# A change to a kernel

A Trainium2 kernel in raw Bass. Each change is traced through the code before it is run; then its result is given, and at the end why.

## The inputs

The reference program's inputs, by name, type and shape:

~~~text
x: float32 [3125, 128]
src: int32 [100000]
dst: int32 [100000]
L0_gnn_Wl0: float32 [128, 256]
L0_gnn_bl0: float32 [256]
L0_gnn_Wr0: float32 [128, 256]
L0_gnn_Wl1: float32 [256, 128]
L0_gnn_bl1: float32 [128]
L0_gnn_Wr1: float32 [256, 128]
L0_gnn_scale0: float32 []
L0_gnn_scale1: float32 []
L1_gnn_in_W: float32 [128, 128]
L1_gnn_in_b: float32 [128]
L1_gnn_dn_W: float32 [3, 128, 128]
L1_gnn_dn_b: float32 [3, 128]
L1_gnn_dn_g: float32 [3, 128]
L1_gnn_dn_beta: float32 [3, 128]
L1_gnn_pool_w: float32 [3, 128]
L1_gnn_bot_W: float32 [128, 128]
L1_gnn_bot_b: float32 [128]
L1_gnn_up_W: float32 [3, 256, 128]
L1_gnn_up_b: float32 [3, 128]
L1_gnn_up_g: float32 [3, 128]
L1_gnn_up_beta: float32 [3, 128]
L1_gnn_out_W: float32 [128, 128]
L1_gnn_out_b: float32 [128]
~~~

## The kernel

This version passes the check below. Parts that the changes do not touch are left out, as marked.

~~~python
from contextlib import ExitStack
import concourse.bass as bass
from concourse import mybir
ALU = mybir.AluOpType
ACT = mybir.ActivationFunctionType
AX = mybir.AxisListType
F32 = mybir.dt.float32
F16 = mybir.dt.float16
BF16 = mybir.dt.bfloat16
FP8 = mybir.dt.float8e4
I32 = mybir.dt.int32
U32 = mybir.dt.uint32
P = 128
NODES, FEAT, EDGES = 3125, 128, 100000
TILES = -(-NODES // P)
TAIL = NODES - (TILES - 1) * P
PAD = TILES * P
BLOCKS = 7
BLOCK = 448
COLS = BLOCKS * BLOCK
assert NODES <= COLS <= PAD
WIN = 8
WINDOWS = COLS // WIN
SLOTS = 384
CHUNKS = SLOTS // P
GRAIN = 32
# ... lines 27 to 35 stand in the diff
SUMS = [("agg", 0), ("agg", 1), ("agg", 2), ("deg", 0), ("agg", 3), ("agg", 4), ("deg", 1), ("agg", 5), ("deg", 2),
        ("agg", 6), ("deg", 3)] + [("agg", u) for u in range(7, 12)]
LEVEL_NODES = (NODES, NODES // 2, NODES // 4, NODES // 8)
CONVS = (("in", 0, 0, 1, None), ("dn", 0, 1, 1, 0), ("dn", 1, 2, 1, 1), ("dn", 2, 3, 1, 2), ("bot", 3, 4, 1, None),
         ("up", 2, 5, 2, 0), ("up", 1, 7, 2, 1), ("up", 0, 9, 2, 2), ("out", 0, 11, 1, None))
W_SLOTS = 12
POOLED = (2, 3, 4)
UNSCALED = (1, 5)
FIRST_UNIT = 3
V_IN_B, V_DN_B, V_DN_G, V_DN_BETA, V_POOL, V_BOT_B, V_UP_B, V_UP_G, V_UP_BETA, V_OUT_B = 0, 1, 4, 7, 10, 13, 14, 17, 20, 23
V_ROWS = 24
UNIT_SCALE = 8192.0
RSQRT_MAGIC = 1597463007.0
GROUPS4 = [(t, min(4, TILES - t)) for t in range(0, TILES, 4)]
# ... lines 50 to 57 left out
def gnn_kernel(nc, a, out):
    with ExitStack() as ctx:
        def sb(name, shape, dt):
            return ctx.enter_context(nc.sbuf_tensor(name, shape, dt))
        def sem(name):
            return ctx.enter_context(nc.semaphore(name))
        def dram(name, shape, dt):
            return nc.dram_tensor(name, shape, dt, kind="Internal").ap()
        last_row = dram("last_row", (EDGES // GRAIN,), F32)
        src_table = dram("src_table", (ROWS, SLOTS), I32)
        dst_table = dram("dst_table", (ROWS, SLOTS), I32)
# ... lines 69 to 71 left out
        adj = sb("adj", [P, TILES * PAD], FP8)
        region1 = sb("region1", [P, 6400], F32)
        region2 = sb("region2", [P, 6400], F32)
        region3 = sb("region3", [P, 6400], F32)
        ident = sb("ident", [P, P], F32)
        iota_lo = sb("iota_lo", [P, P], BF16)
# ... lines 78 to 83 stand in the diff
        minus15 = sb("minus15", [P, 1], F32)
        excess = sb("excess", [P, WINDOWS // 2], F32)
        parts = sb("parts", [P, 6400], F32)
        nodebuf = sb("nodebuf", [P, PAD], F32)
        weights = sb("weights", [P, W_SLOTS, P], F32)
        scales = sb("scales", [P, 2], F32)
        vec_rows = sb("vec_rows", [V_ROWS, P], F32)
        vecs = sb("vecs", [P, V_ROWS], F32)
        ones = sb("ones", [P, P], F32)
        bounds = sb("bounds", [P, W_SLOTS], F32)
        fit = sb("fit", [P, 9], F32)
        unfit = sb("unfit", [P, 9], F32)
        bn = sb("bn", [P, 8], F32)
# ... lines 97 to 100 left out
        pool_norm = sb("pool_norm", [P, 3], F32)
        steps_iota = sb("steps_iota", [P, 4, FAN], F32)
        search = sb("search", [P, 64], F32)
# ... lines 104 to 125 left out
        h0t, agg0t = region2[:, 0:PAD], region2[:, PAD:2 * PAD]
        parts0 = parts[:, 0:3200].bitcast(F16).rearrange("p (t k f) -> p t k f", t=TILES, k=2)
        parts1 = parts[:, :].bitcast(F16).rearrange("p (t k f) -> p t k f", t=TILES, k=2)
        squares = parts[:, 3200:6400]
        out0 = region1[:, :].rearrange("p (t f) -> p t f", t=TILES)
        h1t = region2[:, :].rearrange("p (m n) -> p m n", m=2)
        agg1t = region1[:, :].rearrange("p (m n) -> p m n", m=2)
        squares1 = parts[:, :].rearrange("p (m n) -> p m n", m=2)
        junk0 = parts[:, 3200:6400].bitcast(BF16).rearrange("p (t f) -> p t f", t=TILES)
        junk1 = region3[:, 0:3200].bitcast(BF16).rearrange("p (t f) -> p t f", t=TILES)
        junk2 = parts[:, 0:1600].bitcast(BF16).rearrange("p (t f) -> p t f", t=TILES)
        proj_tmp = region3[:, 6400 - 512:6400].rearrange("p (r f) -> p r f", r=2)
        out1 = region3[:, 0:PAD]
        nodes_t = region2[:, 0:PAD]
        agg_t = region2[:, PAD:2 * PAD]
        skip_t = region1[:, 0:PAD]
# ... lines 142 to 147 stand in the diff
        last_all = region1[:, 1024:1024 + EDGES // GRAIN]
        compared = region2[:, 0:EDGES // GRAIN]
        edge_src = region2[:, 3200:3200 + GROUPS * SLOTS].bitcast(I32).rearrange("p (g s) -> p g s", g=GROUPS)
        edge_dst = region2[:, 4800:4800 + GROUPS * SLOTS].bitcast(I32).rearrange("p (g s) -> p g s", g=GROUPS)
        work = [region1[:, 4352 + SLOTS * k:4352 + SLOTS * (k + 1)] for k in range(4)]
        lo_rows = region2[:, 0:GROUPS * SLOTS].rearrange("p (g s) -> p g s", g=GROUPS)
        key_rows = region2[:, 1600:1600 + GROUPS * SLOTS].rearrange("p (g s) -> p g s", g=GROUPS)
# ... lines 155 to 163 stand in the diff
        table_in = sem("table_in")
        last_picked = sem("last_picked")
        last_out = sem("last_out")
        last_back = sem("last_back")
        pool_step = sem("pool_step")
        consts_ready = sem("consts_ready")
        rows_known = sem("rows_known")
        gathered = [sem(f"gathered{g}") for g in range(GROUPS)]
        keyed = sem("keyed")
        turned = sem("turned")
        by_edge_ready = sem("by_edge_ready")
        dve_step = sem("dve_step")
        hot_ready = sem("hot_ready")
# ... lines 177 to 182 stand in the diff
        pads_zeroed = sem("pads_zeroed")
        x_in = sem("x_in")
        weights_in = sem("weights_in")
        vec_turned = sem("vec_turned")
        abs_ready = sem("abs_ready")
        bound_ready = sem("bound_ready")
        diag_ready = sem("diag_ready")
        row_ready = sem("row_ready")
# ... lines 191 to 198 left out
        h0t_ready = sem("h0t_ready")
# ... lines 200 to 208 left out
        blocks_out = sem("blocks_out")
        agg_zeroed = sem("agg_zeroed")
        sq_ready = sem("sq_ready")
# ... lines 212 to 238 left out
        weights_fit = sem("weights_fit")
# ... lines 240 to 245 left out
        flag_sums_out = sem("flag_sums_out")
# ... lines 247 to 258 left out
        N_WEIGHTS = 15
        def row_of(vector):
            return vector.rearrange("(o n) -> o n", o=1)
        def load_x(eng, signal):
            whole = (TILES - 1) * P
            eng.dma_start(nodebuf[:, 0:whole].rearrange("p (t f) -> p t f", f=FEAT),
                          a["x"][0:whole, :].rearrange("(t p) f -> p t f", p=P)).then_inc(signal, DMA)
            eng.dma_start(nodebuf[0:TAIL, whole:PAD], a["x"][whole:NODES, :]).then_inc(signal, DMA)
# ... lines 267 to 280 stand in the diff
            loaded = 0
            for i, (kind, level, slot, slots, norm) in enumerate(CONVS):
                if i == 0 or i in POOLED:
                    sp.wait_ge(dkrows_ready, level + 1)
                    sp.dma_start(dk_dram[level], dk_rows).then_inc(dk_out, DMA)
                    sp.wait_ge(dk_out, DMA * (level + 1))
                row = dk_dram[level].rearrange("(v t) p -> v (t p)", v=2)
                if i == 0 or CONVS[i - 1][1] != level:
                    if i == 0:
                        sp.wait_ge(proj_done, 2 * TILES)
                    sp.wait_ge(blocks_out, BLOCKS * (FIRST_UNIT + i))
                    sp.dma_start(d_all, row[0:1, 0:COLS].broadcast_to((P, COLS))).then_inc(db_in, DMA)
                    if level > 0:
                        sp.wait_ge(xt_ready, i)
                        sp.dma_start(k_all, row[1:2, 0:COLS].broadcast_to((P, COLS))).then_inc(kb_in, DMA)
                if kind == "up":
                    sp.wait_ge(xs_out, DMA * 3)
                    sp.wait_ge(hw_ready, len(GROUPS4) * i)
                    sp.dma_start(skip_t, xs_dram[level]).then_inc(xs_in, DMA)
                if i in (1, 2, 3):
                    sp.wait_ge(xt_ready, i + 1)
                    sp.dma_start(xs_dram[level], nodes_t).then_inc(xs_out, DMA)
            sp.wait_ge(final_ready, len(GROUPS4))
# ... lines 304 to 306 left out
            sp.dma_start(out[whole:NODES, :], nodebuf[0:TAIL, whole:PAD]).then_inc(stored, DMA)
            sp.wait_ge(stored, 2 * DMA)
        @block.gpsimd
        def _(pool):
            pool.memset(ident[:], 0.0).then_inc(pool_step, 1)
# ... lines 312 to 320 left out
            pool.memset(minus15[:], -15.0).then_inc(consts_ready, 1)
            pool.memset(ones[:], 1.0).then_inc(consts_ready, 1)
            for n, step in enumerate((4096, 256, 16, 1)):
# ... lines 324 to 327 left out
            pool.memset(adj_words[:, :, COLS // 4:PAD // 4], 0).then_inc(adj_placed, 1)
            pool.wait_ge(rows_known, 1)
            pool.wait_ge(table_in, 4 * DMA)
            for g in range(GROUPS):
                for rows, table in ((edge_src, src_table), (edge_dst, dst_table)):
# ... lines 333 to 343 stand in the diff
                pool.iota(gen_cols, pattern=[[1, COLS]], base=0, channel_multiplier=0,
                          allow_small_or_imprecise_dtypes=True).then_inc(gen_const, 1)
# ... lines 346 to 349 left out
                for ids, edges in ((gen_all_src, a["src"]), (gen_all_dst, a["dst"])):
                    pool.dma_start(ids[0:EP, :], edges.rearrange("(p c) -> p c", p=EP)).then_inc(gen_ids_in, DMA)
                pool.wait_ge(gen_ids_in, 2 * DMA)
                tables = 0
                for n, (what, which) in enumerate(SUMS):
# ... lines 355 to 376 left out
                    def self_loops(t):
                        pool.tensor_scalar(gen_hot, gen_cols, gen_nodes[:, t:t + 1], None, ALU.is_equal).then_inc(gen_hot_ready, 1)
                    self_loops(0)
                    with pool.Fori(0, EC) as c:
                        pool.wait_ge(gen_used, c + (n * GEN_STEPS + 1))
                        pool.wait_ge(flag_ready, 1)
                        pool.tensor_copy(gen_src[0:EP, :], gen_all_src[0:EP, bass.ds(c, 1)]).then_inc(gen_ids_ready, 1)
                        pool.tensor_copy(gen_dst_f[0:EP, :], gen_all_dst[0:EP, bass.ds(c, 1)]).then_inc(gen_ids_ready, 1)
# ... lines 385 to 395 left out
        def _(dve):
            steps = [0]
            def step(ins):
                ins.then_inc(dve_step, 1)
                steps[0] += 1
                dve.wait_ge(dve_step, steps[0])
            def rsqrt(to, of, half):
                v = nc.vector
                step(v.tensor_scalar(half.bitcast(I32), of.bitcast(I32), 1, None, ALU.logical_shift_right))
                step(v.tensor_scalar(to.bitcast(I32), half.bitcast(I32), -1.0, RSQRT_MAGIC, ALU.mult, ALU.add))
                for _ in range(4):
                    step(v.tensor_tensor(half, to, to, ALU.mult))
                    step(v.scalar_tensor_tensor(half, half, -0.5, of, ALU.mult, ALU.mult))
                    step(v.scalar_tensor_tensor(to, half, 1.5, to, ALU.add, ALU.mult))
# ... lines 410 to 415 left out
            def layernorm(src, to, junk, n):
# ... lines 417 to 424 left out
                rsqrt(inv, total, tiny[:, 11, :])
                return nc.vector.scalar_tensor_tensor(tiles(to), tiles(src), 0.0, per_node(inv), ALU.max, ALU.mult)
            def fit_powers(c0, c1, psum_cols):
                bits = bn[:, 0:1] if c1 - c0 == 1 else tiny[:, 10, 0:c1 - c0]
                f, u = fit[:, c0:c1], unfit[:, c0:c1]
                step(nc.vector.tensor_scalar(bits, psum_cols, 2.0 ** -100, None, ALU.max))
# ... lines 431 to 442 stand in the diff
                dve.wait_ge(weights_fit, fitted[0])
            dve.wait_ge(edges_in, DMA)
# ... lines 445 to 450 stand in the diff
            step(nc.vector.tensor_reduce(tiny[:, 2, :], tiles(region3[:, 0:PAD]), AX.X, ALU.add))
            norm0 = tiny[:, 3, :]
# ... lines 453 to 488 stand in the diff
                late, outside = work[2], work[3]
                loc = key_rows[:, g, :]
                nc.vector.tensor_scalar(low, edge_src[:, g, :], P - 1, None, ALU.bitwise_and)
                nc.vector.tensor_scalar(high, edge_src[:, g, :], 7, 3, ALU.logical_shift_right, ALU.logical_shift_left)
                step(nc.vector.tensor_scalar(loc, edge_dst[:, g, :], win_base[:, g:g + 1], None, ALU.subtract))
                nc.vector.tensor_copy(lo_rows[:, g, :], low)
                step(nc.vector.tensor_scalar(late, loc, float(WIN), None, ALU.is_ge))
                step(nc.vector.scalar_tensor_tensor(outside, loc, 0.0, late, ALU.is_lt, ALU.max,
                                                    accum_out=uncovered[:, g:g + 1]))
                step(nc.vector.tensor_tensor(loc, loc, high, ALU.add))
                nc.vector.scalar_tensor_tensor(loc, outside, 4096.0, loc, ALU.mult, ALU.add).then_inc(keyed, 1)
# ... lines 500 to 515 stand in the diff
                if t == 0:
                    diag = adj[:, 0:n * (PAD + P)].rearrange("p (t n) -> p t n", t=n)[:, :, 0:P]
                    one = ident[:, :].rearrange("p (o n) -> p o n", o=1).broadcast_to((P, n, P))
                else:
                    diag, one = adj[:, o:o + P], ident[:]
                nc.vector.tensor_tensor(diag, diag, one, ALU.add, saturate=False).then_inc(adj_ready, 1)
            def degrees(level):
                with dve.If(general > 0):
# ... lines 524 to 527 left out
                    for b in range(BLOCKS):
                        nc.vector.tensor_copy(gen_degrees[:, b * BLOCK:(b + 1) * BLOCK], psum[:, b, 0:BLOCK]).then_inc(gen_degrees_back, 1)
                    dve.wait_ge(gen_degrees_back, (BLOCKS + 1) * (level + 1))
# ... lines 531 to 541 left out
            def blocks_of(unit, b0, b1, take):
                for b in range(b0, b1):
                    if b in (0, 4):
                        dve.wait_ge(agg_half, 2 * unit + (1 if b == 0 else 2))
                    take(b).then_inc(blocks_out, 1)
            def first_agg(to):
                return lambda b: nc.vector.tensor_scalar(to[:, b * BLOCK:(b + 1) * BLOCK], psum[:, b, 0:BLOCK],
                                                         1.0 / UNIT_SCALE, None, ALU.mult)
            def project(layer, n, width, bias, factor, to):
                for t in range(TILES):
# ... lines 552 to 554 left out
                    step(nc.vector.tensor_tensor(tmp, psum[:, t % 4, 256:256 + width], bias[:], ALU.add))
                    nc.vector.scalar_tensor_tensor(to[:, t, :], psum[:, t % 4, 0:width], factor[:, t:t + 1], tmp,
                                                   ALU.mult, ALU.add).then_inc(proj_done, 1)
            def agg_factor(layer, norm):
# ... lines 559 to 561 left out
                inverse_norms(factor, other, total)
                step(nc.vector.tensor_scalar(factor, factor, scales[:, layer:layer + 1], None, ALU.mult))
                step(nc.vector.tensor_tensor(factor, factor, norm, ALU.mult))
# ... lines 565 to 571 stand in the diff
            step(nc.vector.tensor_scalar(search[:, 19:20], psum[:, 7, 1:2], 0.0, None, ALU.is_gt))
            nc.vector.tensor_tensor(flag[:], search[:, 18:19], search[:, 19:20], ALU.max).then_inc(flag_ready, 1)
            dve.wait_ge(flag_ready, 1)
            general = dve.value_load(flag[0:1, 0:1], min_val=0, max_val=1)
            step(nc.vector.memset(dcol[:, 0, 1, :], 1.0))
            step(nc.vector.memset(dcol[:, 0, 1, TILES - 1:TILES], 0.0))
            step(nc.vector.memset(dcol[0:TAIL, 0, 1, TILES - 1:TILES], 1.0))
# ... lines 579 to 585 stand in the diff
            dve.wait_ge(ss_ready, 1)
            inverse_norms(tiny[:, 5, :], tiny[:, 6, :], tiny[:, 8, :])
# ... lines 588 to 611 left out
            layernorm(out1, out1, region1[:, 0:PAD], 2).then_inc(h2_ready, 1)
            dve.wait_ge(h2_ready, 1)
            degrees(0)
            dve.wait_ge(h2t_ready, len(GROUPS4))
# ... lines 616 to 678 left out
            for i, (kind, level, slot, slots, norm) in enumerate(CONVS):
# ... lines 680 to 703 left out
                dve.wait_ge(blocks_out, BLOCKS * (unit + 1))
# ... lines 705 to 716 left out
                else:
                    g, beta, bias = ((V_DN_G, V_DN_BETA, V_DN_B) if kind == "dn" else (V_UP_G, V_UP_BETA, V_UP_B))
# ... lines 719 to 731 left out
                    rsqrt(gain, inv, half)
# ... lines 733 to 741 left out
            for g, (t0, n) in enumerate(GROUPS4):
                dve.wait_ge(final_turned, g + 1)
                nc.vector.tensor_tensor(nodebuf[:, t0 * P:(t0 + n) * P], nodebuf[:, t0 * P:(t0 + n) * P],
# ... lines 745 to 750 stand in the diff
                act.dma_start(vec_rows[row:row + 3, :], a["L1_gnn_" + name]).then_inc(weights_in, DMA)
            act.dma_start(vec_rows[V_BOT_B:V_BOT_B + 1, :], row_of(a["L1_gnn_bot_b"])).then_inc(weights_in, DMA)
            act.dma_start(vec_rows[V_OUT_B:V_OUT_B + 1, :], row_of(a["L1_gnn_out_b"])).then_inc(weights_in, DMA)
            act.dma_start(weights[:, 0, :], a["L1_gnn_in_W"]).then_inc(weights_in, DMA)
            act.dma_start(weights[:, 1:4, :], a["L1_gnn_dn_W"].rearrange("s k f -> k s f")).then_inc(weights_in, DMA)
# ... lines 756 to 763 stand in the diff
            nc.scalar.activation(region3[:, 0:PAD], nodebuf[:], ACT.Square).then_inc(h0_squared, 1)
            act.wait_ge(scaled0, 1)
            nc.scalar.activation(parts0[:, :, 0, :], tiles(region3[:, PAD:2 * PAD]), ACT.Copy).then_inc(hi0_ready, 1)
# ... lines 767 to 771 left out
            act.dma_start(bias0[:], row_of(a["L0_gnn_bl0"]).broadcast_to((P, 256))).then_inc(w2_ready, DMA)
            act.dma_start(bias1[:], row_of(a["L0_gnn_bl1"]).broadcast_to((P, P))).then_inc(w2_ready, DMA)
            act.dma_start(scales[:, 0:1], row_of(a["L0_gnn_scale0"]).broadcast_to((P, 1))).then_inc(w2_ready, DMA)
            act.dma_start(scales[:, 1:2], row_of(a["L0_gnn_scale1"]).broadcast_to((P, 1))).then_inc(w2_ready, DMA)
            for g in range(GROUPS):
                for k in range(2):
                    act.wait_ge(turned, 2 * g + k + 1)
                    nc.scalar.activation(by_edge[:, k, :, g * P:(g + 1) * P],
                                         psum[:, 2 * (g % 2) + k, 0:CHUNKS * P].rearrange("p (c w) -> p c w", c=CHUNKS),
                                         ACT.Copy).then_inc(by_edge_ready, 1)
# ... lines 782 to 798 stand in the diff
            nc.scalar.activation(squares, agg0t, ACT.Square).then_inc(sq_ready, 1)
            for t in range(TILES):
                act.wait_ge(proj_done, t + 1)
                last = nc.scalar.activation(junk0[:, t, :], out0[:, t, :], ACT.Square, accum_out=tiny[:, 8, t:t + 1])
            last.then_inc(ss_ready, 1)
            act.wait_ge(h1_ready, 1)
            for t in range(TILES):
                last = nc.scalar.activation(junk1[:, t, :], out0[:, t, :], ACT.Square, accum_out=tiny[:, 8, t:t + 1])
            last.then_inc(h1_squared, 1)
# ... lines 808 to 816 left out
            act.wait_ge(blocks_out, 3 * BLOCKS)
# ... lines 818 to 820 left out
            for t in range(TILES):
                act.wait_ge(proj_done, TILES + t + 1)
                last = nc.scalar.activation(junk2[:, t, :], tiles(out1)[:, t, :], ACT.Square, accum_out=tiny[:, 8, t:t + 1])
            last.then_inc(ss_ready, 1)
            act.wait_ge(centered, 2)
            nc.scalar.activation(region1[:, 0:PAD], out1, ACT.Square).then_inc(squared, 1)
# ... lines 827 to 830 left out
            for i, (kind, level, slot, slots, norm) in enumerate(CONVS):
                for t in range(TILES):
                    act.wait_ge(hw_ready, len(GROUPS4) * i + t // 4 + 1)
                    nc.scalar.activation(parts0[:, t, 0, :], psum[:, 4 + t // 4 % 4, (t % 4) * P:(t % 4 + 1) * P], ACT.Copy,
                                         scale=dcol[:, level, 0, t:t + 1]).then_inc(hi_ready, 1)
                if norm is not None:
# ... lines 837 to 839 left out
                    nc.scalar.activation(squares[:, 0:real], agg_t[:, 0:real], ACT.Square, accum_out=bn[:, 5:6]).then_inc(v_squared, 1)
# ... lines 841 to 843 left out
                    beta = (V_DN_BETA if kind == "dn" else V_UP_BETA) + norm
                    nc.scalar.activation(nodes_t[:, 0:real], agg_t[:, 0:real], ACT.Relu, bias=vecs[:, beta:beta + 1],
                                         scale=bn[:, 3:4]).then_inc(relu_done, 1)
        def input_bound(pe, i):
            _, _, slot, slots, _ = CONVS[i]
            for k in range(slots):
                last = pe.matmul(psum[:, 7, 16 + i:17 + i], abs_w[:, slot + k, :], bounds[:, slot + k:slot + k + 1],
                                 start=(k == 0), stop=(k == slots - 1))
            return last
        def fit_row(pe, n):
            pe.wait_ge(diag_ready, n + 1)
            pe.matmul(psum[:, 7, 0:P], ones[:], diag_fit, start=True, stop=True).then_inc(row_ready, 1)
        @block.tensor
        def _(pe):
# ... lines 858 to 870 stand in the diff
                    if g >= 2:
                        pe.wait_ge(by_edge_ready, 2 * (g - 2) + k + 1)
                    for c in range(CHUNKS):
                        last = pe.transpose(psum[:, 2 * (g % 2) + k, c * P:(c + 1) * P], rows[:, g, c * P:(c + 1) * P], ident[:])
                    last.then_inc(turned, 1)
            for g, (t0, n) in enumerate(GROUPS4):
                pe.wait_ge(by_edge_ready, 2 * GROUPS)
                if g >= 4:
                    pe.wait_ge(h0t_ready, g - 3)
# ... lines 880 to 893 stand in the diff
                first = n * GEN_STEPS
                def products(lhs, k_rows, begin, end):
                    for k in range(len(lhs)):
                        for b in range(BLOCKS):
                            last = pe.matmul(psum[:, b, 0:BLOCK], lhs[k], gen_hot[0:k_rows, b * BLOCK:(b + 1) * BLOCK],
                                             start=begin and k == 0, stop=end and k == len(lhs) - 1)
                    last.then_inc(gen_used, 1)
                    return last
# ... lines 902 to 910 left out
            def aggregate(unit, weight, ready, first):
                with pe.If(general > 0):
                    pe.wait_ge(blocks_out, BLOCKS * unit) if unit > 0 else None
# ... lines 914 to 917 left out
                    general_sum(SUMS.index(("agg", unit)), lambda t: [weight(t, k) for k in range(2)],
                                [gen_rows[0:EP, k * width + m:k * width + m + P] for k in range(2)])
                    pe.wait_ge(gen_used, (SUMS.index(("agg", unit)) + 1) * GEN_STEPS)
# ... lines 921 to 926 stand in the diff
                        pe.wait_ge(blocks_out, BLOCKS * (unit - 1) + (4 if half == 0 else BLOCKS))
                    for t in range(TILES):
                        if half == 0 and ready is not None:
                            pe.wait_ge(ready, first + t)
                        for k in range(2):
                            for b in range(b0, b1):
                                last = pe.matmul(psum[:, b, 0:BLOCK], weight(t, k),
                                                 adj[:, t * PAD + b * BLOCK:t * PAD + (b + 1) * BLOCK],
                                                 start=(t == 0 and k == 0), stop=(t == TILES - 1 and k == 1))
                    last.then_inc(agg_half, 1)
            def row_norms(pairs):
                for t in range(TILES):
                    for m, sq in enumerate(pairs):
                        last = pe.matmul(psum[:, 7, t:t + 1], sq[:, t * P:(t + 1) * P], ones[:, 0:1],
                                         start=(m == 0), stop=(m == len(pairs) - 1))
                last.then_inc(norm_ready, 1)
            def project(layer, sums, rows, wl, wr, width):
                for t in range(TILES):
# ... lines 945 to 947 left out
                    for col, lhs, w in ((0, sums, wl), (256, rows, wr)):
                        for k in range(len(lhs)):
                            last = pe.matmul(psum[:, t % 4, col:col + width], lhs[k][:, t * P:(t + 1) * P], w[k],
                                             start=(k == 0), stop=(k == len(lhs) - 1))
                    last.then_inc(proj_ready, 1)
            def degree_sums(level):
                pe.wait_ge(kept_ready, level + 1)
                with pe.If(general > 0):
# ... lines 956 to 959 left out
                    general_sum(n, lambda t: [gen_kept[:, t, 0:P]], [gen_rows[0:EP, 0:P]])
                    pe.wait_ge(gen_used, (n + 1) * GEN_STEPS)
                    pe.sem_inc(gen_summed, 1)
                    pe.wait_ge(gen_degrees_back, (BLOCKS + 1) * (level + 1))
                    for t in range(TILES):
                        last = pe.matmul(psum[:, 7, t:t + 1], gen_degrees[0:1, t * P:(t + 1) * P], ones[0:1, 0:1], start=True, stop=True)
                    last.then_inc(deg_ready, 1)
                with pe.Else():
                    for d in range(TILES):
                        for t in range(TILES):
                            last = pe.matmul(psum[:, 7, d:d + 1], adj[:, t * PAD + d * P:t * PAD + (d + 1) * P], kept16[:, t:t + 1],
                                             start=(t == 0), stop=(t == TILES - 1))
                    last.then_inc(deg_ready, 1)
            def turn_degrees(level):
                pe.wait_ge(dk_ready, level + 1)
                pe.transpose(psum[0:2 * TILES, 7, P:2 * P], dcol[:, level].rearrange("p v t -> p (v t)"), ident[:]).then_inc(dk_turned, 1)
            pe.wait_ge(flag_sums_in, 1)
            pe.matmul(psum[:, 7, 0:2], ones[:], search[:, 16:18], start=True, stop=True).then_inc(flag_sums_out, 1)
            pe.wait_ge(flag_ready, 1)
# ... lines 979 to 989 stand in the diff
                if g >= 4:
                    pe.wait_ge(h1t_ready, g - 3)
                for m in range(2):
                    for t in range(t0, t0 + n):
                        last = pe.transpose(psum[:, g % 4, (m * n + t - t0) * P:(m * n + t - t0 + 1) * P],
                                            out0[:, t, m * P:(m + 1) * P], ident[:])
                last.then_inc(h1_turned, 1)
# ... lines 997 to 1005 left out
            for g, (t0, n) in enumerate(GROUPS4):
                if g >= 4:
                    pe.wait_ge(h2t_ready, g - 3)
                for t in range(t0, t0 + n):
                    last = pe.transpose(psum[:, g % 4, (t - t0) * P:(t - t0 + 1) * P], out1[:, t * P:(t + 1) * P], ident[:])
                last.then_inc(h2_turned, 1)
# ... lines 1012 to 1014 left out
            for i, (kind, level, slot, slots, norm) in enumerate(CONVS):
                if i == 0:
                    pe.wait_ge(h2t_ready, len(GROUPS4))
                else:
                    pe.wait_ge(xt_ready, i)
                if i in POOLED:
# ... lines 1021 to 1023 left out
                    last.then_inc(score_ready, 1)
                    for _, steps in key_steps(level - 1):
                        for n in [FAN] * len(steps) + [1]:
                            totals += 1
                            pe.wait_ge(totals_in, totals)
                            pe.matmul(psum[:, 7, 0:n], ones[:], search[:, 16:16 + n], start=True, stop=True).then_inc(totals_out, 1)
# ... lines 1030 to 1073 left out
~~~

## The check

Each version is built for the chip and then run in the instruction-level simulator with its race detector on. The run must end, and the outputs must be finite and agree with the reference within bounds. A version can fail by a data race, a semaphore race, a deadlock, NaN or inf, wrong values, a read of memory that it has not written, or a refusal by the build. The simulator fills memory that was never written with NaN and refuses most reads of bytes that still belong to an earlier tile.

## Change 1, to the kernel above

~~~diff
--- before.py
+++ after.py
@@ -27,9 +27,12 @@
 ROWS = (EDGES - SLOTS) // GRAIN + 1
 GROUPS = 4
 KEYS = TILES * WIN
-PER_IT = 8
+PER_IT = 28
 ITS = WINDOWS // PER_IT
+PAIRS = PER_IT // 2
+STAGE = 7
 RING = 4
+POOL_CHUNKS = 2
 EP, EC = 125, 800
 DMA = 16
 GEN_STEPS = EC + TILES
@@ -78,6 +81,7 @@
         iota_key = sb("iota_key", [P, KEYS], BF16)
         win_base = sb("win_base", [P, GROUPS], F32)
         scalars = sb("scalars", [P, 2, CHUNKS, PER_IT], F32)
+        pool_scalars = sb("pool_scalars", [P, POOL_CHUNKS, PER_IT], F32)
         row_f = sb("row_f", [P, GROUPS], F32)
         row_i = sb("row_i", [P, GROUPS], U32)
         uncovered = sb("uncovered", [P, GROUPS], F32)
@@ -142,6 +146,7 @@
         d_all = region1[:, PAD:PAD + COLS]
         k_all = region3[:, 0:COLS]
         abs_w = parts[:, 3200:3200 + W_SLOTS * P].rearrange("p (s f) -> p s f", s=W_SLOTS)
+        diag_fits = parts[:, 4800:4800 + 7 * P].rearrange("p (n f) -> p n f", n=7)
         diag_fit = parts[:, 4800:4800 + P]
         dst_in = region1[0:EP, 0:EC].bitcast(I32)
         last_in = region1[0:EP, EC:EC + EC // GRAIN]
@@ -155,9 +160,9 @@
         by_edge = region1[:, 0:2 * CHUNKS * 512].rearrange("p (k c w) -> p k c w", k=2, c=CHUNKS)
         hot_lo = region3[:, 0:RING * CHUNKS * 64].bitcast(BF16).rearrange("p (r c n) -> p r c n", r=RING, c=CHUNKS)
         hot_key = region3[:, 768:768 + RING * CHUNKS * 100].bitcast(BF16).rearrange("p (r c n) -> p r c n", r=RING, c=CHUNKS)
-        stage = region3[:, 2048:2048 + 4 * 100].bitcast(FP8).rearrange("p (b t n) -> p b t n", b=4, t=TILES)
-        stage_words = region3[:, 2048:2048 + 4 * 100].bitcast(U32).rearrange("p (b t n) -> p b t n", b=4, t=TILES)
-        relu_out = region3[:, 2560:2560 + 4 * 200].bitcast(BF16).rearrange("p (b n) -> p b n", b=4)
+        stage = region3[:, 2048:2048 + 1400].bitcast(FP8).rearrange("p (s t n) -> p s t n", s=2, t=TILES)
+        stage_words = region3[:, 2048:2048 + 1400].bitcast(U32).rearrange("p (s t n) -> p s t n", s=2, t=TILES)
+        relu_out = region2[:, 3200:3200 + STAGE * 200].bitcast(BF16).rearrange("p (b n) -> p b n", b=STAGE)
         adj_words = adj[:, :].bitcast(U32).rearrange("p (t n) -> p t n", t=TILES)
         psum = ctx.enter_context(nc.psum_tensor("psum", [P, 8, 512], F32))
         edges_in = sem("edges_in")
@@ -177,6 +182,8 @@
         window_done = sem("window_done")
         bank_free = sem("bank_free")
         stage_free = sem("stage_free")
+        pool_hot = sem("pool_hot")
+        pool_scalars_ready = sem("pool_scalars_ready")
         adj_placed = sem("adj_placed")
         adj_ready = sem("adj_ready")
         scalars_ready = sem("scalars_ready")
@@ -267,14 +274,14 @@
         @block.sync
         def _(sp):
             sp.dma_start(dst_in, a["dst"].rearrange("(p c) -> p c", p=EP)).then_inc(edges_in, DMA)
+            sp.wait_ge(last_picked, 1)
+            sp.dma_start(last_row.rearrange("(p c) -> p c", p=EP), last_in).then_inc(last_out, DMA)
+            sp.wait_ge(last_out, DMA)
+            sp.dma_start(last_all, last_row.rearrange("(o c) -> o c", o=1).broadcast_to((P, EDGES // GRAIN))).then_inc(last_back, DMA)
             for table, edges in ((src_table, a["src"]), (dst_table, a["dst"])):
                 for r0, r1 in ((0, ROWS // 16 * 16), (ROWS // 16 * 16, ROWS)):
                     rows = bass.AP(edges.tensor, r0 * GRAIN, [[GRAIN, r1 - r0], [1, SLOTS]])
                     sp.dma_start(table[r0:r1, :], rows).then_inc(table_in, DMA)
-            sp.wait_ge(last_picked, 1)
-            sp.dma_start(last_row.rearrange("(p c) -> p c", p=EP), last_in).then_inc(last_out, DMA)
-            sp.wait_ge(last_out, DMA)
-            sp.dma_start(last_all, last_row.rearrange("(o c) -> o c", o=1).broadcast_to((P, EDGES // GRAIN))).then_inc(last_back, DMA)
             sp.wait_ge(parts0_ready, 1)
             sp.wait_ge(h0t_ready, len(GROUPS4))
             load_x(sp, x_again)
@@ -333,11 +340,23 @@
                     pool.indirect_dma_start(out=rows[:, g, :], out_offset=None, in_=table,
                                             in_offset=bass.IndirectOffsetOnAxis(ap=row_i[:, g:g + 1], axis=0)
                                             ).then_inc(gathered[g], DMA)
-            pool.sem_inc(stage_free, 4)
+            pool.sem_inc(stage_free, 2)
+            pool.sem_inc(pool_hot, 1)
+            pool.wait_ge(by_edge_ready, 2 * GROUPS)
             with pool.Fori(0, ITS) as it:
-                for b in range(4):
-                    pool.wait_ge(bank_free, 4 * it + (4 + b + 1))
-                    pool.tensor_copy(adj_words[:, :, bass.ds(16 * it + 4 * b, 4)], stage_words[:, b]).then_inc(stage_free, 1)
+                pool.wait_ge(pool_hot, it * PER_IT + 1)
+                pool.tensor_copy(pool_scalars[:], by_edge[:, 0, 0:POOL_CHUNKS, bass.ds(PER_IT * it, PER_IT)]).then_inc(pool_scalars_ready, 1)
+                pool.wait_ge(pool_scalars_ready, it + 1)
+                for w in range(PER_IT):
+                    pool.wait_ge(window_done, it * PER_IT + (w + 1))
+                    pool.wait_ge(table_in, 4 * DMA)
+                    for c in range(POOL_CHUNKS):
+                        last = pool.tensor_scalar(hot_lo[:, w % RING, c, :], iota_lo[:], pool_scalars[:, c, w:w + 1], None, ALU.is_equal)
+                    last.then_inc(pool_hot, 1)
+                    if w in (2 * STAGE + 3, PER_IT - 1):
+                        k = 0 if w < PER_IT - 1 else 1
+                        pool.wait_ge(bank_free, it * PAIRS + (STAGE + STAGE * (k + 1)))
+                        pool.tensor_copy(adj_words[:, :, bass.ds(it * (2 * PER_IT) + k * PER_IT, PER_IT)], stage_words[:, k]).then_inc(stage_free, 1)
             pool.wait_ge(flag_ready, 1)
             general = pool.value_load(flag[0:1, 0:1], min_val=0, max_val=1)
             with pool.If(general > 0):
@@ -431,12 +450,11 @@
                 step(nc.vector.tensor_scalar(bits.bitcast(I32), bits.bitcast(I32), 0x7F800000, None, ALU.bitwise_and))
                 step(nc.vector.tensor_scalar(f.bitcast(I32), bits.bitcast(I32), -1.0, float(268 << 23), ALU.mult, ALU.add))
                 step(nc.vector.tensor_scalar(u.bitcast(I32), f.bitcast(I32), -1.0, float(254 << 23), ALU.mult, ALU.add))
-            fitted = [0]
             def fit_weights(i):
                 _, _, slot, slots, _ = CONVS[i]
                 fitted[0] += 1
                 nc.vector.tensor_scalar(diag_fit, ident[:], fit[:, i:i + 1], None, ALU.mult).then_inc(diag_ready, 1)
-                dve.wait_ge(row_ready, fitted[0])
+                dve.wait_ge(row_ready, fitted[0] - len(fixed) + 1)
                 w = weights[:, slot:slot + slots, :]
                 row = psum[:, 7:8, 0:P].broadcast_to((P, slots, P))
                 nc.vector.tensor_tensor(w, w, row, ALU.mult).then_inc(weights_fit, 1)
@@ -445,6 +463,11 @@
             nc.vector.tensor_copy(last_in, dst_in.rearrange("p (c k) -> p c k", k=GRAIN)[:, :, GRAIN - 1]).then_inc(last_picked, 1)
             nc.vector.memset(nodebuf[:, PAD - P:PAD], 0.0).then_inc(pads_zeroed, 1)
             dve.wait_ge(consts_ready, 11)
+            dve.wait_ge(last_back, DMA)
+            for g in range(GROUPS):
+                step(nc.vector.tensor_scalar(compared, last_all, win_base[:, g:g + 1], 0.0, ALU.is_lt, ALU.add,
+                                             accum_out=row_f[:, g:g + 1]))
+            nc.vector.tensor_scalar(row_i[:], row_f[:], float(ROWS - 1), None, ALU.min).then_inc(rows_known, 1)
             dve.wait_ge(x_in, 2 * DMA)
             layernorm(nodebuf[:], nodebuf[:], region3[:, 0:PAD], 1).then_inc(h0_ready, 1)
             dve.wait_ge(h0_squared, 1)
@@ -453,36 +476,9 @@
             inverse_norms(tiny[:, 4, :], norm0, tiny[:, 2, :])
             step(nc.vector.tensor_scalar(tiny[:, 4, :], tiny[:, 4, :], UNIT_SCALE, None, ALU.mult))
             nc.vector.tensor_tensor(tiles(region3[:, PAD:2 * PAD]), tiles(nodebuf[:]), per_node(tiny[:, 4, :]), ALU.mult).then_inc(scaled0, 1)
-            dve.wait_ge(vec_turned, 1)
-            step(nc.vector.tensor_copy(vecs[:], psum[:, 7, 0:V_ROWS]))
-            step(nc.vector.tensor_tensor(search[:, 0:3], vecs[:, V_POOL:V_POOL + 3], vecs[:, V_POOL:V_POOL + 3], ALU.mult))
-            magnitude = search[:, 16:16 + V_ROWS]
-            step(nc.vector.tensor_scalar(magnitude.bitcast(I32), vecs[:].bitcast(I32), 0x7FFFFFFF, None, ALU.bitwise_and))
-            step(nc.vector.memset(bounds[:], 1.0))
-            step(nc.vector.memset(bounds[:, 0:1], 11.4))
-            for slot, g, beta in [(2 + k, V_DN_G + k, V_DN_BETA + k) for k in range(3)] + \
-                                 [(6 + 2 * k, V_DN_G + 2 - k, V_DN_BETA + 2 - k) for k in range(3)] + \
-                                 [(7 + 2 * k, V_UP_G + k, V_UP_BETA + k) for k in range(2)] + [(11, V_UP_G + 2, V_UP_BETA + 2)]:
-                step(nc.vector.scalar_tensor_tensor(bounds[:, slot:slot + 1], magnitude[:, g:g + 1], 56.0, magnitude[:, beta:beta + 1],
-                                                    ALU.mult, ALU.add))
-            dve.wait_ge(weights_in, N_WEIGHTS * DMA)
-            nc.vector.tensor_scalar(abs_w.bitcast(I32), weights[:].bitcast(I32), 0x7FFFFFFF, None, ALU.bitwise_and).then_inc(abs_ready, 1)
-            dve.wait_ge(bound_ready, 1)
-            step(nc.vector.tensor_scalar(pool_norm[:], psum[:, 7, 32:35], 1e-30, None, ALU.max))
-            step(nc.vector.tensor_copy(search[:, 4:7], pool_norm[:]))
-            rsqrt(pool_norm[:], search[:, 4:7], search[:, 8:11])
-            fit_powers(0, 9, psum[:, 7, 16:25])
-            for i in range(len(CONVS)):
-                if i not in UNSCALED:
-                    fit_weights(i)
             dve.wait_ge(hi0_ready, 1)
             nc.vector.tensor_tensor(parts0[:, :, 1, :], tiles(region3[:, PAD:2 * PAD]), parts0[:, :, 0, :], ALU.subtract).then_inc(parts0_ready, 1)
             dve.wait_ge(parts0_ready, 1)
-            dve.wait_ge(last_back, DMA)
-            for g in range(GROUPS):
-                step(nc.vector.tensor_scalar(compared, last_all, win_base[:, g:g + 1], 0.0, ALU.is_lt, ALU.add,
-                                             accum_out=row_f[:, g:g + 1]))
-            nc.vector.tensor_scalar(row_i[:], row_f[:], float(ROWS - 1), None, ALU.min).then_inc(rows_known, 1)
             for g in range(GROUPS):
                 dve.wait_ge(gathered[g], 2 * DMA)
                 low, high = work[0].bitcast(I32), work[1].bitcast(I32)
@@ -500,16 +496,17 @@
             dve.wait_ge(by_edge_ready, 2 * GROUPS)
             dve.sem_inc(hot_ready, 1)
             with dve.Fori(0, ITS) as it:
-                dve.wait_ge(hot_ready, 8 * it + 1)
-                nc.vector.tensor_copy(scalars[:], by_edge[:, :, :, bass.ds(8 * it, 8)]).then_inc(scalars_ready, 1)
+                dve.wait_ge(hot_ready, it * PER_IT + 1)
+                nc.vector.tensor_copy(scalars[:], by_edge[:, :, :, bass.ds(PER_IT * it, PER_IT)]).then_inc(scalars_ready, 1)
                 dve.wait_ge(scalars_ready, it + 1)
                 for w in range(PER_IT):
-                    dve.wait_ge(window_done, 8 * it + (w + 1))
+                    dve.wait_ge(window_done, it * PER_IT + (w + 1))
                     for c in range(CHUNKS):
-                        nc.vector.tensor_scalar(hot_lo[:, w % RING, c, :], iota_lo[:], scalars[:, 0, c, w:w + 1], None, ALU.is_equal)
+                        if c >= POOL_CHUNKS:
+                            nc.vector.tensor_scalar(hot_lo[:, w % RING, c, :], iota_lo[:], scalars[:, 0, c, w:w + 1], None, ALU.is_equal)
                         last = nc.vector.tensor_scalar(hot_key[:, w % RING, c, :], iota_key[:], scalars[:, 1, c, w:w + 1], None, ALU.is_equal)
                     last.then_inc(hot_ready, 1)
-            dve.wait_ge(stage_free, 4 + 4 * ITS)
+            dve.wait_ge(stage_free, 2 + 2 * ITS)
             for t in range(0, TILES, TILES - 1):
                 n = TILES - 1 if t == 0 else 1
                 o = t * (PAD + P)
@@ -565,7 +562,7 @@
                 return factor
             dve.wait_ge(adj_ready, 2)
             step(nc.vector.tensor_reduce(search[:, 16:17], uncovered[:], AX.X, ALU.add))
-            dve.wait_ge(bank_free, 4 + 4 * ITS)
+            dve.wait_ge(bank_free, STAGE + PAIRS * ITS)
             nc.vector.tensor_reduce(search[:, 17:18], excess[:], AX.X, ALU.add).then_inc(flag_sums_in, 1)
             dve.wait_ge(flag_sums_out, 1)
             step(nc.vector.tensor_scalar(search[:, 18:19], psum[:, 7, 0:1], float(GROUPS * P * SLOTS - EDGES), None, ALU.not_equal))
@@ -579,7 +576,37 @@
             nc.vector.tensor_copy(kept16[:], dcol[:, 0, 1, :]).then_inc(kept_ready, 1)
             dve.wait_ge(kept_ready, 1)
             nc.vector.memset(agg0t[:, COLS:PAD], 0.0).then_inc(agg_zeroed, 1)
-            blocks_of(0, 0, BLOCKS, first_agg(agg0t))
+            dve.wait_ge(vec_turned, 1)
+            step(nc.vector.tensor_copy(vecs[:], psum[:, 7, 0:V_ROWS]))
+            step(nc.vector.tensor_tensor(search[:, 0:3], vecs[:, V_POOL:V_POOL + 3], vecs[:, V_POOL:V_POOL + 3], ALU.mult))
+            magnitude = search[:, 16:16 + V_ROWS]
+            step(nc.vector.tensor_scalar(magnitude.bitcast(I32), vecs[:].bitcast(I32), 0x7FFFFFFF, None, ALU.bitwise_and))
+            step(nc.vector.memset(bounds[:], 1.0))
+            step(nc.vector.memset(bounds[:, 0:1], 11.4))
+            for slot, g, beta in [(2 + k, V_DN_G + k, V_DN_BETA + k) for k in range(3)] + \
+                                 [(6 + 2 * k, V_DN_G + 2 - k, V_DN_BETA + 2 - k) for k in range(3)] + \
+                                 [(7 + 2 * k, V_UP_G + k, V_UP_BETA + k) for k in range(2)] + [(11, V_UP_G + 2, V_UP_BETA + 2)]:
+                step(nc.vector.scalar_tensor_tensor(bounds[:, slot:slot + 1], magnitude[:, g:g + 1], 56.0, magnitude[:, beta:beta + 1],
+                                                    ALU.mult, ALU.add))
+            dve.wait_ge(weights_in, N_WEIGHTS * DMA)
+            nc.vector.tensor_scalar(abs_w.bitcast(I32), weights[:].bitcast(I32), 0x7FFFFFFF, None, ALU.bitwise_and).then_inc(abs_ready, 1)
+            blocks_of(0, 0, 4, first_agg(agg0t))
+            dve.wait_ge(bound_ready, 1)
+            step(nc.vector.tensor_scalar(pool_norm[:], psum[:, 7, 32:35], 1e-30, None, ALU.max))
+            step(nc.vector.tensor_copy(search[:, 4:7], pool_norm[:]))
+            rsqrt(pool_norm[:], search[:, 4:7], search[:, 8:11])
+            fit_powers(0, 9, psum[:, 7, 16:25])
+            fixed = [i for i in range(len(CONVS)) if i not in UNSCALED]
+            for n, i in enumerate(fixed):
+                nc.vector.tensor_scalar(diag_fits[:, n, :], ident[:], fit[:, i:i + 1], None, ALU.mult).then_inc(diag_ready, 1)
+            blocks_of(0, 4, BLOCKS, first_agg(agg0t))
+            dve.wait_ge(row_ready, 1)
+            for n, i in enumerate(fixed):
+                _, _, slot, slots, _ = CONVS[i]
+                w = weights[:, slot:slot + slots, :]
+                row = psum[:, n // 4:n // 4 + 1, n % 4 * P:(n % 4 + 1) * P].broadcast_to((P, slots, P))
+                nc.vector.tensor_tensor(w, w, row, ALU.mult).then_inc(weights_fit, 1)
+            fitted = [len(fixed)]
             dve.wait_ge(w2_ready, 8 * DMA)
             factor = agg_factor(0, norm0)
             project(0, 0, 256, bias0, factor, out0)
@@ -745,6 +772,8 @@
                                         psum[:, g, 0:n * P], ALU.add).then_inc(final_ready, 1)
         @block.scalar
         def _(act):
+            act.wait_ge(pads_zeroed, 1)
+            load_x(act, x_in)
             act.dma_start(vec_rows[V_IN_B:V_IN_B + 1, :], row_of(a["L1_gnn_in_b"])).then_inc(weights_in, DMA)
             for row, name in ((V_DN_B, "dn_b"), (V_DN_G, "dn_g"), (V_DN_BETA, "dn_beta"), (V_POOL, "pool_w"),
                               (V_UP_B, "up_b"), (V_UP_G, "up_g"), (V_UP_BETA, "up_beta")):
@@ -756,8 +785,6 @@
             act.dma_start(weights[:, 4, :], a["L1_gnn_bot_W"]).then_inc(weights_in, DMA)
             act.dma_start(weights[:, 5:11, :], a["L1_gnn_up_W"].rearrange("s (h k) f -> k (s h) f", h=2)).then_inc(weights_in, DMA)
             act.dma_start(weights[:, 11, :], a["L1_gnn_out_W"]).then_inc(weights_in, DMA)
-            act.wait_ge(pads_zeroed, 1)
-            load_x(act, x_in)
             act.wait_ge(centered, 1)
             nc.scalar.activation(region3[:, 0:PAD], nodebuf[:], ACT.Square).then_inc(squared, 1)
             act.wait_ge(h0_ready, 1)
@@ -782,17 +809,19 @@
             for g, (t0, n) in enumerate(GROUPS4):
                 act.wait_ge(h0_turned, g + 1)
                 nc.scalar.activation(h0t[:, t0 * P:(t0 + n) * P], psum[:, g % 4, 0:n * P], ACT.Copy).then_inc(h0t_ready, 1)
-            act.sem_inc(bank_free, 4)
+            act.sem_inc(bank_free, STAGE)
             act.wait_ge(consts_ready, 5)
             with act.Fori(0, ITS) as it:
-                for b in range(4):
-                    act.wait_ge(window_done, 8 * it + (RING + 2 * b + 2))
-                    act.wait_ge(stage_free, 4 * it + (b + 1))
-                    act.wait_ge(bank_free, 4 * it + (b + 1))
-                    nc.scalar.activation(relu_out[:, b], psum[:, 4 + b, 0:2 * KEYS], ACT.Relu, bias=minus15[:],
-                                         accum_out=excess[:, bass.ds(4 * it + b, 1)])
-                    nc.scalar.activation(stage[:, b].rearrange("p t (w j) -> p w t j", w=2),
-                                         psum[:, 4 + b, 0:2 * KEYS].rearrange("p (w t j) -> p w t j", w=2, t=TILES),
+                for b in range(PAIRS):
+                    act.wait_ge(window_done, it * PER_IT + (RING + 2 * b + 2))
+                    if b % STAGE == 0:
+                        act.wait_ge(stage_free, 2 * it + (b // STAGE + 1))
+                    act.wait_ge(bank_free, it * PAIRS + (b + 1))
+                    nc.scalar.activation(relu_out[:, b % STAGE], psum[:, b % STAGE, 0:2 * KEYS], ACT.Relu, bias=minus15[:],
+                                         accum_out=excess[:, bass.ds(it * PAIRS + b, 1)])
+                    at = 2 * WIN * (b % STAGE)
+                    nc.scalar.activation(stage[:, b // STAGE, :, at:at + 2 * WIN].rearrange("p t (w j) -> p w t j", w=2),
+                                         psum[:, b % STAGE, 0:2 * KEYS].rearrange("p (w t j) -> p w t j", w=2, t=TILES),
                                          ACT.Copy, saturate=False).then_inc(bank_free, 1)
             act.wait_ge(blocks_out, BLOCKS)
             act.wait_ge(agg_zeroed, 1)
@@ -858,13 +887,6 @@
             pe.wait_ge(consts_ready, 11)
             pe.wait_ge(weights_in, N_WEIGHTS * DMA)
             pe.transpose(psum[:, 7, 0:V_ROWS], vec_rows[:], ident[0:V_ROWS, 0:V_ROWS]).then_inc(vec_turned, 1)
-            pe.wait_ge(abs_ready, 1)
-            pe.matmul(psum[:, 7, 32:35], ones[:], search[:, 0:3], start=True, stop=True)
-            for i in range(len(CONVS)):
-                bound = input_bound(pe, i)
-            bound.then_inc(bound_ready, 1)
-            for n, i in enumerate(i for i in range(len(CONVS)) if i not in UNSCALED):
-                fit_row(pe, n)
             for g in range(GROUPS):
                 pe.wait_ge(keyed, g + 1)
                 for k, rows in enumerate((lo_rows, key_rows)):
@@ -880,14 +902,17 @@
                 for t in range(t0, t0 + n):
                     last = pe.transpose(psum[:, g % 4, (t - t0) * P:(t - t0 + 1) * P], nodebuf[:, t * P:(t + 1) * P], ident[:])
                 last.then_inc(h0_turned, 1)
+            pe.wait_ge(h0t_ready, len(GROUPS4))
             pe.sem_inc(window_done, RING)
             with pe.Fori(0, ITS) as it:
                 for w in range(PER_IT):
-                    pe.wait_ge(hot_ready, 8 * it + (w + 2))
+                    pe.wait_ge(hot_ready, it * PER_IT + (w + 2))
+                    pe.wait_ge(pool_hot, it * PER_IT + (w + 2))
+                    b = w // 2 % STAGE
                     if w % 2 == 0:
-                        pe.wait_ge(bank_free, 4 * it + (w // 2 + 1))
+                        pe.wait_ge(bank_free, it * PAIRS + (w // 2 + 1))
                     for c in range(CHUNKS):
-                        last = pe.matmul(psum[:, 4 + w // 2, (w % 2) * KEYS:(w % 2 + 1) * KEYS], hot_lo[:, w % RING, c, :],
+                        last = pe.matmul(psum[:, b, (w % 2) * KEYS:(w % 2 + 1) * KEYS], hot_lo[:, w % RING, c, :],
                                          hot_key[:, w % RING, c, :], start=(c == 0), stop=(c == CHUNKS - 1))
                     last.then_inc(window_done, 1)
             def general_sum(n, weight, rows):
@@ -921,6 +946,12 @@
                     pe.sem_inc(agg_half, 2)
                 with pe.Else():
                     fast_aggregate(unit, weight, ready, first)
+            def bound_all():
+                pe.wait_ge(abs_ready, 1)
+                pe.matmul(psum[:, 7, 32:35], ones[:], search[:, 0:3], start=True, stop=True)
+                for i in range(len(CONVS)):
+                    bound = input_bound(pe, i)
+                bound.then_inc(bound_ready, 1)
             def fast_aggregate(unit, weight, ready, first):
                 for half, (b0, b1) in enumerate(((0, 4), (4, BLOCKS))):
                     if unit > 0:
@@ -979,11 +1010,19 @@
             general = pe.value_load(flag[0:1, 0:1], min_val=0, max_val=1)
             pe.wait_ge(adj_ready, 2)
             pe.wait_ge(parts0_ready, 1)
+            bound_all()
             aggregate(0, lambda t, k: parts0[:, t, k, :], None, 0)
+            fixed = len(CONVS) - len(UNSCALED)
+            pe.wait_ge(blocks_out, 4)
+            pe.wait_ge(diag_ready, fixed)
+            for n in range(fixed):
+                last = pe.matmul(psum[:, n // 4, n % 4 * P:(n % 4 + 1) * P], ones[:], diag_fits[:, n, :], start=True, stop=True)
+            last.then_inc(row_ready, 1)
             pe.wait_ge(sq_ready, 1)
             row_norms([squares])
             pe.wait_ge(blocks_out, BLOCKS)
             pe.wait_ge(w2_ready, 8 * DMA)
+            pe.wait_ge(weights_fit, fixed)
             project(0, [agg0t], [h0t], [wl0[:]], [wr0[:]], 256)
             pe.wait_ge(h1_ready, 1)
             for g, (t0, n) in enumerate(GROUPS2):
~~~

### Trace

1. Hunks in order.
 - Constants: PER_IT 28, ITS = 392/28 = 14, PAIRS 14, STAGE 7, POOL_CHUNKS 2. New `pool_scalars`.
 - Views: `diag_fits` = parts 4800:5696; `stage` = region3 2048:3448; `relu_out` moves to region2 3200:4600.
 - New semaphores `pool_hot`, `pool_scalars_ready`.
 - SP: the `last_row` round trip goes before the table DMAs.
 - Pool: builds `hot_lo` chunks 0 and 1, copies `stage` twice per trip.
 - DVE: `rows_known` work moves early; vec/bounds/fit work moves after the flag; `fit_weights` counts change.
 - ACT: `load_x` first; pair loop over banks 0..6.
 - PE: bounds and fit rows leave the start; windows use banks 0..6; `bound_all` and seven `diag_fits` matmuls surround aggregate 0.

2. Start-up order. DVE waits `last_back` before `x_in`. SP needs `last_picked`, which DVE increments just after `edges_in`. ACT needs `pads_zeroed`, also issued earlier by DVE. No cycle appears. `compared` (region2 0:3125) and `last_all` (region1 1024:4149) meet no live data then, and `edge_src` starts at 3200. Closed.

3. Window counts. `window_done` starts at 4, `pool_hot` and `hot_ready` at 1, `bank_free` at 7, `stage_free` at 2. W=0: Pool needs `window_done` 1, has 4. W=4 reuses ring slot 0 and needs 5, reached when PE finishes W=0. PE at W waits W+2 on both hot semaphores, reached by 1+(W+1). Last W=391: 393 = 1+392. Pair 7 reuses bank 0 and waits `bank_free` 8, reached after ACT finishes pair 0. Closed.

4. Could the stage copies deadlock? Pool at w=17 waits `bank_free` it*14+14, meaning pair 6, windows up to 13, all already supplied. ACT's pair 7 waits `stage_free` 2*it+2: 2 in trip 0, and 2+2*it after both copies of the preceding trip. At w=27 Pool waits it*14+21, pair 13, needing `pool_hot` it*28+29, already incremented by that window's `last.then_inc(pool_hot, 1)`. Trip 13 finishes at `stage_free` 30 = 2+28, DVE's wait. Word columns reach 13*56+28+28 = 784 = COLS/4. No deadlock.

5. Moved buffers. `relu_out` lies over `edge_src`, whose last read precedes `keyed`, hence `by_edge_ready` and the windows. `stage` overlaps region3 3200:3448, the scaled h0; DVE's subtraction reads it before `parts0_ready`, which DVE waits on before any hot row. Pool's `tensor_scalar` and copies touch SBUF only, as the Trainium skill's PSUM page demands of GpSimd. `by_edge` reads follow `by_edge_ready` 8. Closed.

6. Fit buffers: who overwrites `diag_fits`? DVE writes parts 4800:5696 and increments `diag_ready` seven times. PE then runs:
 `pe.wait_ge(blocks_out, 4)`, `pe.wait_ge(diag_ready, fixed)`, and matmuls reading `diag_fits[:, n, :]`, ending in `row_ready`.
 DVE meanwhile goes from the `diag_ready` loop straight to `blocks_of(0, 4, BLOCKS, ...)`, whose only wait is `agg_half` 2, issued by PE before these matmuls. It takes `blocks_out` from 4 to 7.
 ACT has `act.wait_ge(blocks_out, BLOCKS)`, `act.wait_ge(agg_zeroed, 1)`, then `nc.scalar.activation(squares, agg0t, ACT.Square)`. `squares` is parts 3200:6400, which contains 4800:5696.
 Is there an edge from PE's reads to ACT's write? `row_ready` is awaited by DVE only after `blocks_out` is 7, and ACT waits neither on it nor on `weights_fit`. ACT may square as soon as block 6 is copied, with PE yet to read a diagonal. The read and the write are unordered. In the old order the diagonals were consumed long before `blocks_out`.

7. The neighbours in the same area. `abs_w` (3200:4736) is read in `bound_all`, before `aggregate(0)`, so `agg_half` and `blocks_out` carry that order to ACT. The diagonal matmuls write banks 0 and 1 while DVE reads banks 4 to 6; `blocks_out` 4 releases 0 and 1. Project waits `weights_fit` 7 before writing banks 0 to 3. `row_norms` in bank 7 follows `diag_ready`, after DVE's last bank-7 read. Only `diag_fits` stays open.

8. Bank 7 contents. PE's `pe.transpose(psum[:, 7, 0:V_ROWS], ...)` is still at the start, but DVE's `step(nc.vector.tensor_copy(vecs[:], psum[:, 7, 0:V_ROWS]))` now follows the flag. Between them PE issues `pe.matmul(psum[:, 7, 0:2], ones[:], search[:, 16:18], start=True, stop=True)`, and DVE waits `flag_sums_out` before the copy. The Trainium skill's PSUM page says a `first_mm` matmul overwrites its output elements, so columns 0 and 1 hold the flag sums. Column 0 is V_IN_B: it becomes 4*128*384-100000 = 96608 on the normal path instead of the `in` bias. Column 1, the first `dn` bias, becomes the excess sum. These accesses are ordered through `flag_sums_out`, so this is a wrong value, not a race. The lines applying the bias are left out.

9. Later fits. `fitted` starts at 7, so the first late `fit_weights` makes 8 and waits `row_ready` 2; the batch gave 1 and the late `fit_row` gives the second. The count agrees.

10. Weighing. Two faults remain. The overwritten bias columns are certain but show only when outputs are compared. The unordered pair, PE reading `diag_fits` and ACT writing `squares`, is missing its edge on every schedule, and a detector that follows semaphore order meets it during the run at conv layer 0, long before the outputs. The forecast is a data race on parts 4800:5696, with wrong values as the alternative if the detector judges only by actual overlap in time.

Verdict before the run: it fails with a data race (chance of passing: 3 in 100).

### Result

The version failed with a data race.

~~~text
RaceCondition: Single-core race (core 0)
WRITE(parts) without proper synchronization with prior op READ(parts) which is PE instruction #1591, but this WRITE is only synchronized with PE instructions through #1590.
Prior Instruction I-6999 :  PE Matmult wait:S[diag_ready]>=7 out=[dt.float32@psum_set:[[4096, 128], [1, 128]]] in=[dt.float32@parts_set+4800:[[6400, 128], [1, 128]], dt.float32@ones_set:[[128, 128], [1, 128]]] start_tensor_calc=True stop_tensor_calc=True tile_size=(128, 128) tile_position=(0, 0) 
Current Instruction I-5211 : ACT Activation wait:S[agg_zeroed]>=1 out=[dt.float32@parts_set+3200:[[6400, 128], [1, 3200]]] in=[dt.float32@region2_set+3200:[[6400, 128], [1, 3200]], 0, 1, 0] func=ActivationFunctionType.Square  update:S[sq_ready]++1
~~~

## Trying a fix

Step 6 found the race: #1591 waits `diag_ready` 7 and reads a diagonal at parts+4800; the `ACT` write covers parts+3200, count 3200. `row_ready` 1 supplies its edge. Step 8 found the overwritten biases; columns 40:42 keep the flag sums off columns 0:24.

~~~diff
--- before.py
+++ after.py
@@ -566,6 +566,6 @@
             nc.vector.tensor_reduce(search[:, 17:18], excess[:], AX.X, ALU.add).then_inc(flag_sums_in, 1)
             dve.wait_ge(flag_sums_out, 1)
-            step(nc.vector.tensor_scalar(search[:, 18:19], psum[:, 7, 0:1], float(GROUPS * P * SLOTS - EDGES), None, ALU.not_equal))
-            step(nc.vector.tensor_scalar(search[:, 19:20], psum[:, 7, 1:2], 0.0, None, ALU.is_gt))
+            step(nc.vector.tensor_scalar(search[:, 18:19], psum[:, 7, 40:41], float(GROUPS * P * SLOTS - EDGES), None, ALU.not_equal))
+            step(nc.vector.tensor_scalar(search[:, 19:20], psum[:, 7, 41:42], 0.0, None, ALU.is_gt))
             nc.vector.tensor_tensor(flag[:], search[:, 18:19], search[:, 19:20], ALU.max).then_inc(flag_ready, 1)
             dve.wait_ge(flag_ready, 1)
@@ -826,4 +826,5 @@
             act.wait_ge(blocks_out, BLOCKS)
             act.wait_ge(agg_zeroed, 1)
+            act.wait_ge(row_ready, 1)
             nc.scalar.activation(squares, agg0t, ACT.Square).then_inc(sq_ready, 1)
             for t in range(TILES):
@@ -1006,5 +1007,5 @@
                 pe.transpose(psum[0:2 * TILES, 7, P:2 * P], dcol[:, level].rearrange("p v t -> p (v t)"), ident[:]).then_inc(dk_turned, 1)
             pe.wait_ge(flag_sums_in, 1)
-            pe.matmul(psum[:, 7, 0:2], ones[:], search[:, 16:18], start=True, stop=True).then_inc(flag_sums_out, 1)
+            pe.matmul(psum[:, 7, 40:42], ones[:], search[:, 16:18], start=True, stop=True).then_inc(flag_sums_out, 1)
             pe.wait_ge(flag_ready, 1)
             general = pe.value_load(flag[0:1, 0:1], min_val=0, max_val=1)
~~~

PE raises `row_ready` after all seven reads and before it waits for `sq_ready`, so the new wait orders the write and closes no cycle. Later `row_ready` increments follow the first on PE. Columns 40:42 miss the vectors in 0:24 and the bounds in 16:25 and 32:35. The remaining risk is a later fault in left-out lines, which the early stop would have hidden; a pass is more likely than not. Chance of passing: 82 in 100.

The patched version passed the check.

The pass confirms that the awaited `row_ready` orders the square behind the diagonal reads; the patched version was not run on a chip. The patch cures the fault and gives up only the overlap of ACT's square with PE's diagonal matmuls. Waiting for `row_ready` on DVE before blocks 4 to 6 would also mend it, with more order. The move of the flag sums was not tested alone, so its need rests on the code.

## Why change 1 failed

The rule comes from the message: a write must be synchronized with the earlier read of the same bytes, and order behind earlier matmuls of the reading engine does not cover a later one. In the passing kernel the first fits used 4800:4928 of the same columns, but DVE waited for `row_ready` in each `fit_weights` before it copied any block, so `blocks_out` carried the order.

A chip could be harmed too (not run): the Trainium skill says engines synchronize only through semaphores, so ACT could replace the diagonals before PE reads them and spoil the weight scaling.

The trace in hindsight. The forecast was right. Step 6 decided it: ACT "waits neither on it nor on `weights_fit`". Recounted: `stage_free` ends at 2 + 28 = 30, the last hot wait is 393, the word columns end at 784, and 196608 - 100000 = 96608. Step 9 leans on left-out callers of `fit_row`, and step 8 on left-out lines that apply the bias. Step 10's doubt about the detector is settled: it reports missing synchronization. Step 8's second fault, flag sums over vector columns 0 and 1 of bank 7, never surfaced in a run; the code supports it, and the patched version removes it by moving the sums to columns 40:42.

To carry over. When a matmul that reads a scratch view is moved later, check that each later write of those bytes by another engine is ordered after that matmul, by a wait of its own or through a chain of waits on other engines, and not merely after the work before the matmul.
